# A change to a kernel

A Trainium2 kernel in raw Bass. Each change is traced through the code before it is run; then its result is given, and at the end why.

## The inputs

From the reference program:

~~~python
kernel_name = 'mk_vit_tower_d1_tok_img1024_r4_948af3'
~~~

The reference program's inputs, by name, type and shape:

~~~text
x: float32 [16, 3, 96, 96]
L0_tok_W: float32 [256, 768]
L0_tok_b: float32 [256]
L0_tok_cls_token: float32 [1, 1, 256]
L0_tok_pos_enc: float32 [1, 37, 256]
L0_attn_wq: float32 [256, 256]
L0_attn_wk: float32 [256, 256]
L0_attn_wv: float32 [256, 256]
L0_attn_wo: float32 [256, 256]
L0_ffn_gate_w: float32 [8, 256]
L0_ffn_w_gate: float32 [1024, 256]
L0_ffn_w_up: float32 [1024, 256]
L0_ffn_w_down: float32 [256, 1024]
L0_ffn_A1: float32 [8, 16, 256]
L0_ffn_B1: float32 [8, 1024, 16]
L0_ffn_A3: float32 [8, 16, 256]
L0_ffn_B3: float32 [8, 1024, 16]
L0_ffn_A2: float32 [8, 16, 1024]
L0_ffn_B2: float32 [8, 256, 16]
~~~

## The kernel

This version passes the check below. Parts that the changes do not touch are left out, as marked.

~~~python
from contextlib import ExitStack
import numpy as np
import concourse.bass as bass
from concourse import mybir
ALU = mybir.AluOpType
ACT = mybir.ActivationFunctionType
AX_X = mybir.AxisListType.X
F32 = mybir.dt.float32
F32R = mybir.dt.float32r
BF16 = mybir.dt.bfloat16
P = 128
IMAGES, CHANNELS, SIDE, PATCH = 16, 3, 96, 16
D = 256
F = 1024
EXPERTS, RANK = 8, 16
GRID = SIDE // PATCH
ROWS = GRID * GRID + 1
HALVES = 2
HALF_IMAGES = IMAGES // HALVES
GROUP_IMAGES = 3
GROUPS = -(-HALF_IMAGES // GROUP_IMAGES)
GR = GROUP_IMAGES * ROWS
GRE = GR + 1
HT = HALF_IMAGES * ROWS
HP = GROUPS * GR
HPE = HP + 1
KX = CHANNELS * PATCH * PATCH // P
KD = D // P
FT = F // P
# ... lines 30 to 37 left out
C_ORDER = C_SIN + ROWS
C_ALL = C_ORDER + EXPERTS * EXPERTS
M_QK = 0
M_A13 = M_QK + KD * 4 * P
M_GATE = M_A13 + KD * 2 * P
M_B2 = M_GATE + KD * EXPERTS
M_ALL = M_B2 + KD * P
T_UP = 0
T_B13 = T_UP + 2 * KD * P
T_A2 = T_B13 + 2 * P
# ... lines 48 to 53 stand in the diff
    ctx = ExitStack()
    with ctx:
        def sb(name, shape, dt=F32, where=ctx):
            return where.enter_context(nc.sbuf_tensor(name, shape, dt))
        def pair(name, cols, where=ctx):
            return [sb(f"{name}_{part}", [P, cols], F32R, where) for part in ("hi", "lo")]
        def sem(name):
            return ctx.enter_context(nc.semaphore(name))
        def as_f32(ap):
            return ap.bitcast(F32)
# ... lines 64 to 67 left out
        small = pair("small", M_ALL)
        vo = pair("vo", KD * D)
        resid = [sb(f"resid{h}", [GR, GROUPS, D]) for h in range(HALVES)]
        xnorm = sb("xnorm", [GR, GROUPS, D])
        xT = [pair(f"xT{h}", KD * HPE) for h in range(HALVES)]
        stats = sb("stats", [GR, GROUPS, 6])
        moments = sb("moments", [GR, GROUPS, 2])
        spread = sb("spread", [GR, GROUPS])
        minus_half = sb("minus_half", [GR, GROUPS])
# ... lines 77 to 80 left out
        neg_top = sb("neg_top", [GR, GROUPS])
# ... lines 82 to 95 left out
        weight = sb("weight", [P, 2, HT])
        slot_in = sb("slot_in", [P, 2, 2, HT])
        slot_inr = pair("slot_inr", 4 * HT)
        act_ring = sb("act_ring", [P, 2, 2, HT])
# ... lines 100 to 112 left out
        ffn = [pair(f"ffn{t}", T_ALL) for t in range(FT // 2)]
# ... lines 114 to 118 left out
        bank = [ctx.enter_context(nc.psum_tensor(f"bank{i}", [P, 512], F32)) for i in range(8)]
# ... lines 120 to 141 left out
        s_rows, s_ident, s_pads, s_mhalf = sem("table_summed"), sem("ident_bf_ready"), sem("pads_cleared"), sem("minus_half_ready")
        tok_mm, resid_ready = sem("tok_mm"), sem("resid_ready")
        vo_mm, vo_hi, vo_lo = sem("vo_mm"), sem("vo_hi_ready"), sem("vo_lo_ready")
        stats_ready, moments_ready, spread_ready = sem("stats_ready"), sem("moments_ready"), sem("spread_ready")
        rstd_ready, xnorm_ready = sem("rstd_ready"), sem("xnorm_ready")
        xT_mm, xT_hi, xT_lo = sem("xT_mm"), sem("xT_hi_ready"), sem("xT_lo_ready")
        qk_mm, rot_read, rot_ready = sem("qk_mm"), sem("rot_read"), sem("rot_ready")
# ... lines 149 to 151 left out
        s_mm, s_masked, s_top, s_negtop = sem("scores_mm"), sem("scores_masked"), sem("top_ready"), sem("neg_top_ready")
        p_ready, inv_ready = sem("probs_ready"), sem("inv_total_ready")
        pT_mm, pT_hi, pT_lo, pv_mm = sem("pT_mm"), sem("pT_hi_ready"), sem("pT_lo_ready"), sem("pv_mm")
        h2_ready = sem("h2_ready")
        gate_mm, ranks_mm, logits_ready = sem("gate_mm"), sem("ranks_mm"), sem("logits_ready")
# ... lines 157 to 159 left out
        mask_mm, mask_ready = sem("mask_mm"), sem("mask_ready")
        weight_mm, weight_ready = sem("weight_mm"), sem("weight_ready")
        slot_masked, slot_in_ready, slot_hi, slot_lo = (sem("slot_masked"), sem("slot_in_ready"), sem("slot_hi_ready"),
                                                        sem("slot_lo_ready"))
        gate1_mm, up1_mm, gate2_mm, up2_mm = sem("gate1_mm"), sem("up1_mm"), sem("gate2_mm"), sem("up2_mm")
        silu1, silu2, act1, act2 = sem("silu1_done"), sem("silu2_done"), sem("act1_done"), sem("act2_done")
        actw, act_hi, act_lo = sem("act_weighted"), sem("act_hi_ready"), sem("act_lo_ready")
        mixed, mix_hi, mix_lo = sem("mixed"), sem("mix_hi_ready"), sem("mix_lo_ready")
        down_mm = sem("down_mm")
# ... lines 169 to 192 stand in the diff
            return bank[(2, 6)[h] + s]
        def weight_bank(h, s):
            return bank[(4, 6)[h] + s]
        def logit_psum(h):
            return rank_bank(h, 1)[0:GR, HT:HT + GROUPS * EXPERTS]
# ... lines 198 to 201 left out
        def _(sp):
            for i, name in enumerate(NAMES):
# ... lines 204 to 206 left out
                slot, src, _parts = load_at[name]
# ... lines 208 to 214 left out
        def _(pool):
            def inv_std(n):
# ... lines 217 to 219 left out
                nc.gpsimd.tensor_tensor(rstd[:], spread[:], minus_half[:], ALU.pow).then_inc(rstd_ready, 1)
            def lo_part(name):
                pool.wait_ge(hi_done, NAMES.index(name) + 1)
                slot, _src, (hi, lo) = load_at[name]
                nc.gpsimd.tensor_tensor(lo, slot, as_f32(hi), ALU.subtract).then_inc(lo_done[name], 1)
            def rotated_queries(h):
                pool.wait_ge(rot_read, 8 * h + 4)
# ... lines 227 to 232 stand in the diff
                    pool.wait_ge(mix_lo, n - 1)
                nc.gpsimd.tensor_tensor(mix_ring[:, n % 2, :], act_ring[:, n % 2, 0, :],
                                        act_ring[:, n % 2, 1, :], ALU.add).then_inc(mixed, 1)
            nc.gpsimd.memset(minus_half[:], -0.5).then_inc(s_mhalf, 1)
            pool.wait_ge(s_mhalf, 1)
            for i in range(3):
                lo_part(f"w{i}")
            lo_part("valout")
            pool.wait_ge(tok_mm, GROUPS)
            for i in range(4):
                for part in qk:
                    last = nc.gpsimd.memset(as_f32(part[:, i * HPE + HT:(i + 1) * HPE]), 0.0)
# ... lines 245 to 267 stand in the diff
                slot, _src, (hi, _lo) = load_at[name]
                nc.scalar.activation(hi, slot, ACT.Copy).then_inc(hi_done, 1)
            def xT_hi_part(n):
                act.wait_ge(xT_mm, n + 1)
                for k in range(KD):
                    nc.scalar.activation(xT[n % 2][0][:, k * HPE:k * HPE + HP], xT_bank(n, k)[:, 0:HP],
                                         ACT.Copy).then_inc(xT_hi, 1)
# ... lines 275 to 280 left out
            def qk_hi_part(h, s):
                if h and s == 0:
                    act.wait_ge(s_mm, h)
                for parity in range(2):
                    if s == 0:
                        act.wait_ge(rot_ready_q, 2 * h + parity + 1)
                    else:
                        act.wait_ge(rot_ready, 2 * h + parity + 1)
                    at = (2 * parity + s) * HPE
                    nc.scalar.activation(qk[0][:, at:at + HT], rot[s][2 * parity][:], ACT.Copy).then_inc(qk_hi, 1)
            def exp_scores(h):
                act.wait_ge(s_negtop, h + 1)
                if h:
                    act.wait_ge(inv_ready, h)
                for g in range(GROUPS):
                    nc.scalar.activation(scores[:, g, :], scores[:, g, :], ACT.Exp, bias=neg_top[:, g:g + 1],
                                         scale=SCORE_SCALE, accum_out=total[:, g:g + 1]).then_inc(p_ready, 1)
            def pT_hi_part(h):
                act.wait_ge(pT_mm, h + 1)
                if h:
                    act.wait_ge(pv_mm, h)
# ... lines 302 to 310 stand in the diff
                act.wait_ge(gap_ready, h + 1)
                nc.scalar.activation(gap_tanh[:], gap[:], ACT.Tanh, scale=0.5).then_inc(tanh_ready, 1)
            def mask_copy(h):
                act.wait_ge(mask_mm, h + 1)
                for s in range(2):
                    nc.scalar.activation(mask[h][:, s, :], mask_bank(h, s)[:, 0:HT], ACT.Copy).then_inc(mask_ready, 1)
            def weight_copy(h):
                act.wait_ge(weight_mm, h + 1)
                if h:
                    act.wait_ge(actw, FT)
# ... lines 321 to 331 stand in the diff
                    if n >= 2:
                        act.wait_ge(mixed, n - 1)
# ... lines 334 to 340 stand in the diff
                if n >= 2:
                    act.wait_ge(down_mm, n - 1)
                nc.scalar.activation(actr[n % 2][0][:], act_ring[:, n % 2, :, :].rearrange("p s t -> p (s t)"),
                                     ACT.Copy).then_inc(act_hi, 1)
                act.wait_ge(mixed, n + 1)
                nc.scalar.activation(mixr[n % 2][0][:], mix_ring[:, n % 2, :], ACT.Copy).then_inc(mix_hi, 1)
# ... lines 347 to 349 left out
            def y_copy(h):
                act.wait_ge(y_mm, h + 1)
                nc.scalar.activation(yT[:, 0, :], y_bank(h, 0)[:, 0:HT], ACT.Copy).then_inc(y_act, 1)
            for name in NAMES[:NAMES.index("x1_0")]:
                hi_part(name)
            act.wait_ge(vo_mm, 1)
            nc.scalar.activation(vo[0][:], vo_bank[:, :], ACT.Copy).then_inc(vo_hi, 1)
            for i in range(3):
                hi_part(f"x1_{i}")
# ... lines 359 to 403 stand in the diff
                    y_copy(0)
            low_hi_part(1)
            y_copy(1)
        @block.vector
        def _(dve):
# ... lines 409 to 412 left out
                dve.wait_ge(s_chain, chain[0])
            def lo_part(name):
# ... lines 415 to 427 stand in the diff
                    dve.wait_ge(stats_ready, GROUPS * n + g + 1)
                    nc.vector.bn_aggr(moments[:, g, :], stats[:, g, :]).then_inc(moments_ready, 1)
            def normalise(h, n):
                dve.wait_ge(rstd_ready, n + 1)
                if n:
                    dve.wait_ge(xT_mm, n)
                for g in range(GROUPS):
                    last = nc.vector.tensor_scalar(xnorm[:, g, :], resid[h][:, g, :], moments[:, g, 0:1],
                                                   rstd[:, g:g + 1], ALU.subtract, ALU.mult)
                last.then_inc(xnorm_ready, 1)
            def embed_rows(h):
                for g in range(GROUPS):
# ... lines 440 to 445 stand in the diff
                    at = slice(k * HPE, k * HPE + HP)
                    nc.vector.tensor_tensor(xT[n % 2][1][:, at], xT_bank(n, k)[:, 0:HP],
                                            as_f32(xT[n % 2][0][:, at]), ALU.subtract).then_inc(xT_lo, 1)
# ... lines 449 to 461 left out
            def qk_lo_part(h, s):
                for parity in range(2):
                    dve.wait_ge(qk_hi, 4 * h + 2 * s + parity + 1)
                    at = (2 * parity + s) * HPE
                    nc.vector.tensor_tensor(qk[1][:, at:at + HT], rot[s][2 * parity][:],
                                            as_f32(qk[0][:, at:at + HT]), ALU.subtract).then_inc(qk_lo, 1)
            def v_lo_part(h):
                dve.wait_ge(v_hi, GROUPS * (h + 1))
                for g in range(GROUPS):
                    at = slice(g * D, (g + 1) * D)
                    nc.vector.tensor_tensor(val[1][0:GR, at], v_bank(h, g), as_f32(val[0][0:GR, at]),
                                            ALU.subtract).then_inc(v_lo, 1)
            def mask_scores(h):
                dve.wait_ge(s_mm, h + 1)
                if h:
                    dve.wait_ge(pT_mm, h)
                nc.vector.tensor_tensor(scores[:], score_bank(h)[0:GR, 0:GROUPS * GRE].rearrange("p (g t) -> p g t", t=GRE),
                                        cst[0:GR, C_MASK:C_MASK + GRE].unsqueeze(1).to_broadcast([GR, GROUPS, GRE]),
                                        ALU.add).then_inc(s_masked, 1)
# ... lines 481 to 486 stand in the diff
                if h:
                    dve.wait_ge(h2_ready, GROUPS * h)
                nc.vector.reciprocal(inv_total[:], total[:]).then_inc(inv_ready, 1)
            def pT_lo_part(h):
                dve.wait_ge(pT_hi, h + 1)
                nc.vector.tensor_tensor(probsT[1][0:GR, :], pT_bank(h)[0:GR, 0:HP], as_f32(probsT[0][0:GR, :]),
                                        ALU.subtract).then_inc(pT_lo, 1)
            def add_attention(h):
                dve.wait_ge(pv_mm, h + 1)
                dve.wait_ge(inv_ready, h + 1)
                for g in range(GROUPS):
# ... lines 498 to 503 stand in the diff
                dve.wait_ge(logits_ready, h + 1)
                all_pairs = [GR, GROUPS, EXPERTS, EXPERTS]
                nc.vector.tensor_reduce(best[:, 0, :], logits[:], AX_X, ALU.max).then_inc(s_chain, 1)
                chain[0] += 1
                link(nc.vector.tensor_tensor(versus[:], logits[:].unsqueeze(2).to_broadcast(all_pairs),
                                             logits[:].unsqueeze(3).to_broadcast(all_pairs), ALU.subtract))
                order = cst[0:GR, C_ORDER:C_ORDER + EXPERTS * EXPERTS]
# ... lines 511 to 514 left out
                link(nc.vector.scalar_tensor_tensor(out=second[:], in0=place[:], scalar=1.0, in1=logits[:],
                                                    op0=ALU.is_equal, op1=ALU.mult))
# ... lines 517 to 519 left out
                nc.vector.tensor_tensor(gap[:], best[:, 0, :], best[:, 1, :], ALU.subtract).then_inc(gap_ready, 1)
                if h:
                    dve.wait_ge(mask_mm, h)
                for s in range(2):
                    nc.vector.tensor_scalar(chosen_x[:, s], place[:].unsqueeze(3).to_broadcast([GR, GROUPS, EXPERTS, RANK]),
                                            float(s), LORA_SCALE, ALU.is_equal, ALU.mult).then_inc(chosen_ready, 1)
                dve.wait_ge(tanh_ready, h + 1)
                for s, sign in enumerate((0.5, -0.5)):
                    nc.vector.tensor_scalar(slot_w[:, s, :], gap_tanh[:], sign, 0.5, ALU.mult, ALU.add).then_inc(s_chain, 1)
                chain[0] += 2
                dve.wait_ge(s_chain, chain[0])
                if h:
# ... lines 532 to 552 stand in the diff
                    dve.wait_ge(up1_mm, n + 1)
                else:
# ... lines 555 to 567 stand in the diff
                dve.wait_ge(act_hi, n + 1)
                nc.vector.tensor_tensor(actr[n % 2][1][:], act_ring[:, n % 2, :, :].rearrange("p s t -> p (s t)"),
                                        as_f32(actr[n % 2][0][:]), ALU.subtract).then_inc(act_lo, 1)
                dve.wait_ge(mix_hi, n + 1)
                nc.vector.tensor_tensor(mixr[n % 2][1][:], mix_ring[:, n % 2, :], as_f32(mixr[n % 2][0][:]),
# ... lines 573 to 579 stand in the diff
                    nc.vector.tensor_tensor(low[:, s, :], low_bank[s][:, 0:HT], mask[h][:, s, :],
                                            ALU.mult).then_inc(low_masked, 1)
# ... lines 582 to 585 left out
            def low_lo_part(h):
                dve.wait_ge(low_hi, h + 1)
                nc.vector.tensor_tensor(lowr[1][:], low_sum, as_f32(lowr[0][:]), ALU.subtract).then_inc(low_lo, 1)
            def y_copy(h):
                dve.wait_ge(y_mm, h + 1)
                nc.vector.tensor_copy(yT[:, 1, :], y_bank(h, 1)[:, 0:HT]).then_inc(y_dve, 1)
            for i in range(3):
                lo_part(f"x0_{i}")
            dve.wait_ge(s_table, 16)
# ... lines 595 to 660 stand in the diff
                    y_copy(0)
            low_sums(1)
# ... lines 663 to 665 left out
        def _(pe):
            def product(dst, w, x, start, stop, open_bank=False):
                nc.tensor.matmul(dst, w[0], x[0], start=start, stop=False, skip_group_check=open_bank)
                nc.tensor.matmul(dst, w[0], x[1], start=False, stop=False, skip_group_check=open_bank)
                return nc.tensor.matmul(dst, w[1], x[0], start=False, stop=stop, skip_group_check=open_bank)
            def cols(parts, a, b, rows=P):
                return [p[0:rows, a:b] for p in parts]
# ... lines 673 to 675 left out
            def embedding(h, tiles):
                for k in tiles:
# ... lines 678 to 689 stand in the diff
                    for k in range(KD):
                        last = product(vo_bank[:, m * D:(m + 1) * D], cols(valout, k * D + m * P, k * D + (m + 1) * P),
                                       cols(valout, (KD + k) * D, (KD + k + 1) * D), k == 0, k == KD - 1)
                last.then_inc(vo_mm, 1)
# ... lines 694 to 708 stand in the diff
                                                   xnorm[:, g, k * P:(k + 1) * P], ident[0:GR, 0:GR])
                last.then_inc(xT_mm, 1)
            def queries_keys(h, s):
                split("qk_w")
                pe.wait_ge(xT_lo, KD * (h + 1))
# ... lines 714 to 721 stand in the diff
                        last = product(rope_bank(s, parity)[:, 0:HT], cols(small, at, at + P),
                                       cols(xT[h], k * HPE, k * HPE + HT), k == 0, k == KD - 1)
                last.then_inc(qk_mm, 1)
# ... lines 725 to 731 stand in the diff
                    for k in range(KD):
                        at = k * HPE + g * GR
                        last = product(v_bank(h, g), cols(xT[h], at, at + GR), cols(vo, k * D, (k + 1) * D),
                                       k == 0, k == KD - 1)
                last.then_inc(v_mm, 1)
            def score(h):
# ... lines 738 to 744 stand in the diff
                    for k in range(KD):
                        q, key = 2 * k * HPE + g * GR, (2 * k + 1) * HPE + g * GR
                        last = product(score_bank(h)[0:GR, g * GRE:(g + 1) * GRE], cols(qk, q, q + GR),
                                       cols(qk, key, key + GRE), k == 0, k == KD - 1)
                last.then_inc(s_mm, 1)
            def transpose_probs(h):
                pe.wait_ge(p_ready, GROUPS * (h + 1))
                for g in range(GROUPS):
                    last = nc.tensor.transpose(pT_bank(h)[0:GR, g * GR:(g + 1) * GR], scores[:, g, 0:GR],
                                               ident[0:GR, 0:GR])
                last.then_inc(pT_mm, 1)
            def weighted_values(h):
                pe.wait_ge(pT_lo, h + 1)
                pe.wait_ge(v_lo, GROUPS * (h + 1))
                if h:
                    pe.wait_ge(s_masked, h + 1)
                for g in range(GROUPS):
                    last = product(v_bank(h, g), cols(probsT, g * GR, (g + 1) * GR, GR),
                                   cols(val, g * D, (g + 1) * D, GR), True, True)
                last.then_inc(pv_mm, 1)
            def gates(h):
# ... lines 766 to 781 stand in the diff
                                       cols(x, k * HPE, k * HPE + HT), k == 0, k == KD - 1)
                last.then_inc(ranks_mm, 1)
            def spread_masks(h):
# ... lines 785 to 790 left out
                for s in range(2):
                    for g in range(GROUPS):
                        rows = group_rows(g)
                        last = nc.tensor.matmul(mask_bank(h, s)[:, g * GR:g * GR + rows],
# ... lines 795 to 797 left out
            def spread_weights(h):
                pe.wait_ge(slots_ready, h + 1)
                if h == 0:
                    pe.wait_ge(ranks_ready, 2)
                else:
                    pe.wait_ge(mask_ready, 2 * (h + 1))
                for s in range(2):
                    for g in range(GROUPS):
                        rows = group_rows(g)
                        last = nc.tensor.matmul(weight_bank(h, s)[:, g * GR:g * GR + rows], slot_wx[:, s, g, :],
                                                ident[0:GR, 0:rows], start=True, stop=True)
                last.then_inc(weight_mm, 1)
            def ffn_cols(t, at):
                return cols(ffn[t], at, at + P)
            def common(n, w):
# ... lines 813 to 838 stand in the diff
                for m in range(KD):
                    for g in range(GROUPS):
                        rows = group_rows(g)
                        nc.tensor.matmul(y_bank(h, m)[:, g * GR:g * GR + rows], resid[h][:, g, m * P:(m + 1) * P],
# ... lines 843 to 854 left out
            def down(n):
# ... lines 856 to 859 left out
                for m in range(KD):
                    last = product(y_bank(h, m)[:, 0:HT], ffn_cols(t, T_DOWN + m * P),
                                   cols(mixr[n % 2], 0, HT), False, False, True)
                last.then_inc(down_mm, 1)
            def low_out(h):
                pe.wait_ge(low_lo, h + 1)
                for m in range(KD):
# ... lines 867 to 882 stand in the diff
            queries_keys(1, 0)
# ... lines 884 to 896 stand in the diff
                    common(n, 1)
                    slot_part(n, 0, 0)
                    slot_part(n, 0, 1)
                elif 0 < n < NS:
                    common(n, 0)
# ... lines 902 to 904 left out
                if n < NS:
# ... lines 906 to 908 left out
                if n < NS:
                    slot_part(n, 1, 1)
# ... lines 911 to 928 stand in the diff
            low_out(1)
def kernel(x, L0_tok_W, L0_tok_b, L0_tok_cls_token, L0_tok_pos_enc, L0_attn_wq, L0_attn_wk, L0_attn_wv, L0_attn_wo,
# ... lines 931 to 936 left out
    def tiles(a):
# ... lines 938 to 985 left out
~~~

## The check

Each version is built for the chip and then run in the instruction-level simulator with its race detector on. The run must end, and the outputs must be finite and agree with the reference within bounds. A version can fail by a data race, a semaphore race, a deadlock, NaN or inf, wrong values, a read of memory that it has not written, or a refusal by the build. The simulator fills memory that was never written with NaN and refuses most reads of bytes that still belong to an earlier tile. The race detector takes semaphore waits and drains, with what follows from them, as order. Queue order serves between TensorE's matmuls and transposes, except in the row-tile case below; on another engine it does not order a compute instruction's write after an earlier compute instruction's read, whatever the distance. It also counts as data races, when nothing orders them, two engines on one PSUM bank and 32-partition quadrant, reads included; two matmuls from different row tiles of one tiling mode into one bank and quadrant; and two Pool instructions in which different Q7 cores both read or both write the same 16 partitions, the cores being counted from each operand's start partition. A wait on an engine's compute instruction covers its earlier compute instructions. Most reads of SBUF or PSUM bytes last written under another tensor's name are refused, padding included.

## Change 1, to the kernel above

~~~diff
--- before.py
+++ after.py
@@ -48,6 +48,7 @@
 T_DOWN = T_A2 + P
 T_ALL = T_DOWN + KD * P
 NS = HALVES * FT
+UP_PAIRS_FROM = FT + 3
 STAGES = 5
 STAGE = T_ALL
 def vit_block(nc, patches, embed_w, value_w, small_w, ffn_w, const, table, out):
@@ -169,24 +170,26 @@
         low_masked, low_ready, low_hi, low_lo = sem("low_masked"), sem("low_ready"), sem("low_hi_ready"), sem("low_lo_ready")
         y_mm, y_act, y_dve, s_out = sem("y_mm"), sem("y_act_copied"), sem("y_dve_copied"), sem("stored")
         s_chain = sem("dve_chain")
+        s_warm = sem("table_warm")
         ident = cst[:, C_ID:C_ID + P]
         def tok_psum(h, g):
-            return bank[g][0:GR, 0:D] if h == 0 else v_bank(0, g)
+            return bank[g][0:GR, 0:D] if h == 0 else bank[4 + g // 2][0:GR, (g % 2) * D:(g % 2) * D + D]
         vo_bank = bank[6]
-        up_gate, up_up = bank[0], bank[1]
+        def up_bank(n, w):
+            return bank[4 * (n % 2) * (n >= UP_PAIRS_FROM) + w]
         low_bank = bank[2:4]
         def y_bank(h, m):
             return bank[(4, 6)[h] + m]
         def xT_bank(n, k):
-            return bank[(0, 0, 0, 6)[n] + k]
+            return bank[(0, 4, 0, 6)[n] + k]
         def rope_bank(s, parity):
             return bank[(6, 2)[s] + parity]
         def v_bank(h, g):
-            return bank[(4, 6)[h] + g // 2][0:GR, (g % 2) * D:(g % 2) * D + D]
+            return bank[(0, 6)[h] + g // 2][0:GR, (g % 2) * D:(g % 2) * D + D]
         def score_bank(h):
-            return bank[(0, 6)[h]]
+            return bank[(2, 6)[h]]
         def pT_bank(h):
-            return bank[(1, 7)[h]]
+            return bank[(3, 7)[h]]
         def rank_bank(h, w):
             return bank[(4, 6)[h] + w]
         def mask_bank(h, s):
@@ -227,6 +230,11 @@
                 nc.gpsimd.tensor_tensor(rot[0][0][:], rot[0][0][:], rot[0][1][:], ALU.subtract).then_inc(rot_ready_q, 1)
                 nc.gpsimd.tensor_tensor(rot[0][2][:], rot[0][2][:], rot[0][3][:], ALU.add).then_inc(rot_ready_q, 1)
             def mix(n):
+                pool.wait_ge(act1, n + 1)
+                pool.wait_ge(act2, n + 1)
+                pool.wait_ge(weight_ready, 2 * (n // FT + 1))
+                at = act_ring[:, n % 2, :, :]
+                nc.gpsimd.tensor_tensor(at, at, weight[:], ALU.mult).then_inc(actw, 1)
                 pool.wait_ge(actw, n + 1)
                 if n >= 2:
                     pool.wait_ge(mix_hi, n - 1)
@@ -245,23 +253,27 @@
             last.then_inc(s_pads, 1)
             inv_std(0)
             lo_part("qk_w")
+            lo_part("rest_w")
             rotated_queries(0)
+            lo_part("ffn0")
+            lo_part("ffn1")
             inv_std(1)
-            lo_part("rest_w")
-            lo_part("ffn0")
+            lo_part("ffn2")
             inv_std(2)
+            lo_part("ffn3")
             rotated_queries(1)
-            lo_part("ffn1")
+            for t in range(4, FT):
+                lo_part(f"ffn{t}")
             for n in range(NS):
                 mix(n)
-                if n + 2 < FT:
-                    lo_part(f"ffn{n + 2}")
-                if n == 2:
+                if n == 0:
                     inv_std(3)
         @block.scalar
         def _(act):
             act.dma_start(table_sb[:], table).then_inc(s_table, 16)
             act.dma_start(cst[:], const).then_inc(s_const, 16)
+            act.wait_ge(s_mhalf, 1)
+            nc.scalar.activation(neg_top[:], minus_half[:], ACT.Exp).then_inc(s_warm, 1)
             def hi_part(name):
                 i = NAMES.index(name)
                 act.wait_ge(loaded[i % STAGES], 16 * (i // STAGES + 1))
@@ -302,9 +314,8 @@
                 nc.scalar.activation(probsT[0][0:GR, :], pT_bank(h)[0:GR, 0:HP], ACT.Copy).then_inc(pT_hi, 1)
             def ranks_copy(h):
                 act.wait_ge(ranks_mm, h + 1)
-                act.wait_ge(logits_ready, h + 1)
-                if h:
-                    act.wait_ge(slot_masked, 2 * h)
+                if h:
+                    act.wait_ge(slot_masked, h)
                 for w in range(2):
                     nc.scalar.activation(ranks[:, w, :], rank_bank(h, w)[:, 0:HT], ACT.Copy).then_inc(ranks_ready, 1)
             def gap_to_tanh(h):
@@ -321,11 +332,12 @@
                 for s in range(2):
                     nc.scalar.activation(weight[:, s, :], weight_bank(h, s)[:, 0:HT], ACT.Copy).then_inc(weight_ready, 1)
             def slot_hi_part(h):
-                act.wait_ge(slot_in_ready, h + 1)
                 if h:
                     act.wait_ge(up2_mm, FT)
-                nc.scalar.activation(slot_inr[0][:], slot_in[:].rearrange("p s w t -> p (s w t)"),
-                                     ACT.Copy).then_inc(slot_hi, 1)
+                for s in range(2):
+                    act.wait_ge(slot_in_ready, 2 * h + s + 1)
+                    nc.scalar.activation(slot_inr[0][:, 2 * s * HT:2 * (s + 1) * HT],
+                                         slot_in[:, s].rearrange("p w t -> p (w t)"), ACT.Copy).then_inc(slot_hi, 1)
             def silu(n, slot):
                 if slot == 0:
                     act.wait_ge(gate1_mm, n + 1)
@@ -334,7 +346,7 @@
                         act.wait_ge(act_lo, n - 1)
                 else:
                     act.wait_ge(gate2_mm, n + 1)
-                nc.scalar.activation(act_ring[:, n % 2, slot, :], up_gate[:, 0:HT],
+                nc.scalar.activation(act_ring[:, n % 2, slot, :], up_bank(n, 0)[:, 0:HT],
                                      ACT.Silu).then_inc((silu1, silu2)[slot], 1)
             def hi_parts(n):
                 act.wait_ge(actw, n + 1)
@@ -359,45 +371,52 @@
             hi_part("qk_w")
             xT_hi_part(0)
             hi_part("rest_w")
+            hi_part("ffn0")
             act.wait_ge(s_pads, 1)
             qk_hi_part(0, 0)
             qk_hi_part(0, 1)
             v_hi_part(0)
-            hi_part("ffn0")
+            hi_part("ffn1")
+            hi_part("ffn2")
             exp_scores(0)
             pT_hi_part(0)
+            hi_part("ffn3")
             xT_hi_part(1)
-            hi_part("ffn1")
+            hi_part("ffn4")
+            hi_part("ffn5")
             xT_hi_part(2)
-            qk_hi_part(1, 0)
-            qk_hi_part(1, 1)
             ranks_copy(0)
             gap_to_tanh(0)
+            mask_copy(0)
+            qk_hi_part(1, 0)
+            slot_hi_part(0)
+            qk_hi_part(1, 1)
             v_hi_part(1)
-            mask_copy(0)
-            slot_hi_part(0)
             weight_copy(0)
-            for n in range(NS):
+            hi_part("ffn6")
+            hi_part("ffn7")
+            exp_scores(1)
+            for n in range(NS + 1):
                 if n == FT:
                     slot_hi_part(1)
+                if n < NS:
+                    silu(n, 0)
+                if n >= 1:
+                    hi_parts(n - 1)
+                if n == FT:
                     weight_copy(1)
-                silu(n, 0)
-                silu(n, 1)
-                if n + 2 < FT:
-                    hi_part(f"ffn{n + 2}")
-                if n == 1:
-                    exp_scores(1)
-                elif n == 2:
+                if n < NS:
+                    silu(n, 1)
+                if n == 0:
                     pT_hi_part(1)
+                elif n == 3:
+                    xT_hi_part(3)
+                elif n == 4:
+                    ranks_copy(1)
                 elif n == 5:
-                    xT_hi_part(3)
+                    gap_to_tanh(1)
                 elif n == 6:
-                    ranks_copy(1)
-                elif n == 7:
                     mask_copy(1)
-                hi_parts(n)
-                if n == 6:
-                    gap_to_tanh(1)
                 elif n == FT + 1:
                     low_hi_part(0)
                 elif n == FT + 2:
@@ -415,13 +434,9 @@
                 dve.wait_ge(hi_done, NAMES.index(name) + 1)
                 slot, _src, (hi, lo) = load_at[name]
                 nc.vector.tensor_tensor(lo, slot, as_f32(hi), ALU.subtract).then_inc(lo_done[name], 1)
-            def moments_of(h, n):
-                for g in range(GROUPS):
-                    if n < 2:
-                        dve.wait_ge(resid_ready, GROUPS * h + g + 1)
-                    else:
-                        dve.wait_ge(h2_ready, GROUPS * h + g + 1)
-                    nc.vector.bn_stats(stats[:, g, :], resid[h][:, g, :]).then_inc(stats_ready, 1)
+            def stats_of(h, g):
+                nc.vector.bn_stats(stats[:, g, :], resid[h][:, g, :]).then_inc(stats_ready, 1)
+            def moments_of(n):
                 if n:
                     dve.wait_ge(xnorm_ready, n)
                 for g in range(GROUPS):
@@ -440,6 +455,11 @@
                     dve.wait_ge(tok_mm, GROUPS * h + (g + 1 if h == 0 else max(g + 1, 2)))
                     nc.vector.tensor_tensor(resid[h][:, g, :], tok_psum(h, g), table_sb[:, 0, :],
                                             ALU.add).then_inc(resid_ready, 1)
+                    if g:
+                        dve.wait_ge(resid_ready, GROUPS * h + g)
+                        stats_of(h, g - 1)
+                dve.wait_ge(resid_ready, GROUPS * (h + 1))
+                stats_of(h, GROUPS - 1)
             def xT_lo_part(n):
                 for k in range(KD):
                     dve.wait_ge(xT_hi, KD * n + k + 1)
@@ -481,6 +501,7 @@
                 dve.wait_ge(s_masked, h + 1)
                 nc.vector.tensor_reduce(top[:], scores[:], AX_X, ALU.max).then_inc(s_top, 1)
                 dve.wait_ge(s_top, h + 1)
+                dve.wait_ge(s_warm, 1)
                 nc.vector.tensor_scalar(neg_top[:], top[:], -SCORE_SCALE, None, ALU.mult).then_inc(s_negtop, 1)
             def inv_sums(h):
                 dve.wait_ge(p_ready, GROUPS * (h + 1))
@@ -498,6 +519,11 @@
                     nc.vector.scalar_tensor_tensor(out=resid[h][:, g, :], in0=v_bank(h, g),
                                                    scalar=inv_total[:, g:g + 1], in1=resid[h][:, g, :],
                                                    op0=ALU.mult, op1=ALU.add).then_inc(h2_ready, 1)
+                    if g:
+                        dve.wait_ge(h2_ready, GROUPS * h + g)
+                        stats_of(h, g - 1)
+                dve.wait_ge(h2_ready, GROUPS * (h + 1))
+                stats_of(h, GROUPS - 1)
             def choose(h):
                 dve.wait_ge(gate_mm, h + 1)
                 nc.vector.tensor_copy(logits[:].rearrange("p g e -> p (g e)"), logit_psum(h)).then_inc(logits_ready, 1)
@@ -532,21 +558,22 @@
                     dve.wait_ge(weight_mm, h)
                 nc.vector.tensor_copy(slot_wx[:], slot_w[:].unsqueeze(3).to_broadcast([GR, 2, GROUPS, P])).then_inc(slots_ready, 1)
             def slot_inputs(h):
-                dve.wait_ge(mask_ready, 2 * (h + 1))
                 dve.wait_ge(ranks_ready, 2 * (h + 1))
-                if h:
-                    dve.wait_ge(slot_lo, h)
                 for s in range(2):
+                    dve.wait_ge(mask_ready, 2 * h + s + 1)
                     nc.vector.tensor_tensor(slot_in[:, s, :, :], ranks[:],
                                             mask[h][:, s, :].unsqueeze(1).to_broadcast([P, 2, HT]),
-                                            ALU.mult).then_inc(slot_masked, 1)
-                dve.wait_ge(slot_masked, 2 * (h + 1))
+                                            ALU.mult).then_inc((slot_in_ready, slot_masked)[s], 1)
+                dve.wait_ge(slot_in_ready, 2 * h + 1)
+                dve.wait_ge(slot_masked, h + 1)
                 nc.vector.tensor_tensor(slot_in[:, 1, :, :], slot_in[:, 1, :, :], slot_in[:, 0, :, :],
                                         ALU.subtract).then_inc(slot_in_ready, 1)
             def slot_lo_part(h):
-                dve.wait_ge(slot_hi, h + 1)
-                nc.vector.tensor_tensor(slot_inr[1][:], slot_in[:].rearrange("p s w t -> p (s w t)"),
-                                        as_f32(slot_inr[0][:]), ALU.subtract).then_inc(slot_lo, 1)
+                for s in range(2):
+                    dve.wait_ge(slot_hi, 2 * h + s + 1)
+                    at = slice(2 * s * HT, 2 * (s + 1) * HT)
+                    nc.vector.tensor_tensor(slot_inr[1][:, at], slot_in[:, s].rearrange("p w t -> p (w t)"),
+                                            as_f32(slot_inr[0][:, at]), ALU.subtract).then_inc(slot_lo, 1)
             def gated(n, slot):
                 if slot == 0:
                     dve.wait_ge(silu1, n + 1)
@@ -555,13 +582,7 @@
                     dve.wait_ge(silu2, n + 1)
                     dve.wait_ge(up2_mm, n + 1)
                 at = act_ring[:, n % 2, slot, :]
-                nc.vector.tensor_tensor(at, up_up[:, 0:HT], at, ALU.mult).then_inc((act1, act2)[slot], 1)
-            def weighted(n):
-                dve.wait_ge(act1, n + 1)
-                dve.wait_ge(act2, n + 1)
-                dve.wait_ge(weight_ready, 2 * (n // FT + 1))
-                at = act_ring[:, n % 2, :, :]
-                nc.vector.tensor_tensor(at, at, weight[:], ALU.mult).then_inc(actw, 1)
+                nc.vector.tensor_tensor(at, up_bank(n, 1)[:, 0:HT], at, ALU.mult).then_inc((act1, act2)[slot], 1)
             def lo_parts(n):
                 if n >= 2:
                     dve.wait_ge(down_mm, n - 1)
@@ -573,7 +594,7 @@
                                         ALU.subtract).then_inc(mix_lo, 1)
             def low_sums(h):
                 dve.wait_ge(down_mm, FT * (h + 1))
-                dve.wait_ge(slot_lo, HALVES)
+                dve.wait_ge(slot_lo, 2 * HALVES)
                 if h:
                     dve.wait_ge(s_out, 16 * h)
                 for s in range(2):
@@ -595,66 +616,67 @@
             nc.vector.tensor_tensor(table_sb[:, 0, :], table_sb[:, 0, :], table_sb[:, 1, :], ALU.add).then_inc(s_rows, 1)
             dve.wait_ge(s_rows, 1)
             embed_rows(0)
-            moments_of(0, 0)
+            moments_of(0)
+            lo_part("x1_0")
+            normalise(0, 0)
             dve.wait_ge(vo_hi, 1)
             nc.vector.tensor_tensor(vo[1][:], vo_bank[:, :], as_f32(vo[0][:]), ALU.subtract).then_inc(vo_lo, 1)
-            for i in range(2):
-                lo_part(f"x1_{i}")
-            normalise(0, 0)
-            lo_part("x1_2")
+            lo_part("x1_1")
             dve.wait_ge(s_const, 16)
             nc.vector.tensor_copy(ident_bf[:], ident).then_inc(s_ident, 1)
             xT_lo_part(0)
+            lo_part("x1_2")
             rotate(0, 0)
             rotate(0, 1)
             rotated_keys(0)
-            embed_rows(1)
             qk_lo_part(0, 0)
             qk_lo_part(0, 1)
             v_lo_part(0)
             mask_scores(0)
-            moments_of(1, 1)
+            embed_rows(1)
+            moments_of(1)
             inv_sums(0)
             pT_lo_part(0)
             normalise(1, 1)
             add_attention(0)
-            moments_of(0, 2)
+            moments_of(2)
             xT_lo_part(1)
             normalise(0, 2)
             rotate(1, 0)
             xT_lo_part(2)
             rotate(1, 1)
+            choose(0)
             rotated_keys(1)
-            choose(0)
+            slot_inputs(0)
+            slot_lo_part(0)
             qk_lo_part(1, 0)
             qk_lo_part(1, 1)
-            slot_inputs(0)
-            slot_lo_part(0)
             v_lo_part(1)
-            for n in range(NS):
+            mask_scores(1)
+            for n in range(NS + 1):
                 if n == FT:
                     slot_lo_part(1)
-                gated(n, 0)
-                gated(n, 1)
-                weighted(n)
-                if n == 1:
-                    mask_scores(1)
-                elif n == 2:
+                if n < NS:
+                    gated(n, 0)
+                if n >= 1:
+                    lo_parts(n - 1)
+                if n < NS:
+                    gated(n, 1)
+                if n == 0:
                     inv_sums(1)
                     pT_lo_part(1)
+                elif n == 1:
+                    add_attention(1)
+                    moments_of(3)
+                elif n == 2:
+                    normalise(1, 3)
                 elif n == 3:
-                    add_attention(1)
-                    moments_of(1, 3)
+                    xT_lo_part(3)
                 elif n == 4:
-                    normalise(1, 3)
-                elif n == 5:
-                    xT_lo_part(3)
+                    choose(1)
                 elif n == 6:
-                    choose(1)
-                elif n == 7:
                     slot_inputs(1)
-                lo_parts(n)
-                if n == FT + 1:
+                elif n == FT + 1:
                     low_sums(0)
                     low_lo_part(0)
                 elif n == FT + 2:
@@ -678,12 +700,15 @@
                     if k % (KX // 3) == 0:
                         split(f"x{h}_{k // (KX // 3)}")
                         split(f"w{k // (KX // 3)}")
-                    for g in range(GROUPS):
-                        at = k * HP + g * GR
-                        last = product(tok_psum(h, g), cols(xhalf[h], at, at + GR),
-                                       cols(embed, k * D, (k + 1) * D), k == 0 and (h, g) != (1, 1), k == KX - 1, h == 1)
-                        if k == KX - 1:
-                            last.then_inc(tok_mm, 1)
+                order = [(k, g) for k in tiles for g in range(GROUPS)]
+                if h == 0 and KX - 1 in tiles:
+                    order = [(k, g) for g in range(GROUPS) for k in tiles]
+                for k, g in order:
+                    at = k * HP + g * GR
+                    last = product(tok_psum(h, g), cols(xhalf[h], at, at + GR),
+                                   cols(embed, k * D, (k + 1) * D), k == 0 and (h, g) != (1, 1), k == KX - 1, h == 1)
+                    if k == KX - 1:
+                        last.then_inc(tok_mm, 1)
             def value_out():
                 split("valout")
                 for m in range(KD):
@@ -694,15 +719,6 @@
             def transpose_rows(n):
                 pe.wait_ge(xnorm_ready, n + 1)
                 pe.wait_ge(s_const, 16)
-                if n == 0:
-                    pe.wait_ge(resid_ready, 2)
-                elif n == 1:
-                    pe.wait_ge(s_masked, 1)
-                    pe.wait_ge(pT_lo, 1)
-                elif n == 2:
-                    pe.wait_ge(xT_lo, 2 * KD)
-                else:
-                    pe.wait_ge(h2_ready, 2 * GROUPS)
                 for k in range(KD):
                     for g in range(GROUPS):
                         last = nc.tensor.transpose(xT_bank(n, k)[:, g * GR:(g + 1) * GR],
@@ -714,8 +730,11 @@
                 if h == 0:
                     pe.wait_ge(vo_lo, 1)
                     pe.wait_ge(resid_ready, GROUPS)
+                elif s == 0:
+                    pe.wait_ge(rot_read, 4)
                 else:
-                    pe.wait_ge(rot_read, 4 * s + 4)
+                    pe.wait_ge(s_masked, 1)
+                    pe.wait_ge(pT_lo, 1)
                 for parity in range(2):
                     for k in range(KD):
                         at = M_QK + (k * 4 + 2 * parity + s) * P
@@ -725,7 +744,7 @@
             def values(h):
                 pe.wait_ge(vo_lo, 1)
                 if h == 0:
-                    pe.wait_ge(resid_ready, 2 * GROUPS)
+                    pe.wait_ge(xT_lo, KD)
                 else:
                     pe.wait_ge(rot_read, 8 * h + 4)
                 for g in range(GROUPS):
@@ -738,7 +757,7 @@
                 pe.wait_ge(qk_lo, 4 * (h + 1))
                 pe.wait_ge(s_pads, 1)
                 if h == 0:
-                    pe.wait_ge(xT_lo, KD)
+                    pe.wait_ge(rot_read, 8)
                 else:
                     pe.wait_ge(v_lo, GROUPS * (h + 1))
                 for g in range(GROUPS):
@@ -766,16 +785,17 @@
                 split("rest_w")
                 pe.wait_ge(xT_lo, KD * (h + 3))
                 if h == 0:
-                    pe.wait_ge(h2_ready, GROUPS)
+                    pe.wait_ge(xT_lo, 2 * KD)
                 x = xT[h]
-                for w in (1, 0):
-                    if w == 0:
-                        for g in range(GROUPS):
-                            for k in range(KD):
-                                at, gt = k * HPE + g * GR, M_GATE + k * EXPERTS
-                                last = product(logit_psum(h)[:, g * EXPERTS:(g + 1) * EXPERTS], cols(x, at, at + GR),
-                                               cols(small, gt, gt + EXPERTS), k == 0, k == KD - 1)
-                        last.then_inc(gate_mm, 1)
+                for g in range(GROUPS):
+                    for k in range(KD):
+                        at, gt = k * HPE + g * GR, M_GATE + k * EXPERTS
+                        last = product(logit_psum(h)[:, g * EXPERTS:(g + 1) * EXPERTS], cols(x, at, at + GR),
+                                       cols(small, gt, gt + EXPERTS), k == 0, k == KD - 1)
+                last.then_inc(gate_mm, 1)
+                for w in range(2):
+                    if w == 1:
+                        pe.wait_ge(logits_ready, h + 1)
                     for k in range(KD):
                         at = M_A13 + (k * 2 + w) * P
                         last = product(rank_bank(h, w)[:, 0:HT], cols(small, at, at + P),
@@ -813,26 +833,24 @@
                 h, t = divmod(n, FT)
                 if n == 0:
                     pe.wait_ge(xT_lo, 3 * KD)
-                elif w == 0:
-                    pe.wait_ge(silu2, n)
+                elif n == UP_PAIRS_FROM:
+                    pe.wait_ge(y_act, 1)
+                    pe.wait_ge(y_dve, 1)
                 else:
-                    pe.wait_ge(act2, n)
+                    pe.wait_ge((silu2, act2)[w], n if n < UP_PAIRS_FROM else n - 1)
                 if h == 0 and w == 0:
                     split(f"ffn{t}")
                 for k in range(KD):
-                    product((up_gate, up_up)[w][:, 0:HT], ffn_cols(t, T_UP + (w * KD + k) * P),
+                    product(up_bank(n, w)[:, 0:HT], ffn_cols(t, T_UP + (w * KD + k) * P),
                             cols(xT[h], k * HPE, k * HPE + HT), k == 0, False)
             def slot_part(n, slot, w):
                 h, t = divmod(n, FT)
-                if slot == 0:
-                    if t == 0:
-                        pe.wait_ge(slot_lo, h + 1)
-                elif w == 0:
-                    pe.wait_ge(silu1, n + 1)
-                else:
-                    pe.wait_ge(act1, n + 1)
+                if t == 0 and w == 0:
+                    pe.wait_ge(slot_lo, 2 * h + slot + 1)
+                if slot == 1:
+                    pe.wait_ge((silu1, act1)[w], n + 1)
                 x = (2 * slot + w) * HT
-                product((up_gate, up_up)[w][:, 0:HT], ffn_cols(t, T_B13 + w * P), cols(slot_inr, x, x + HT),
+                product(up_bank(n, w)[:, 0:HT], ffn_cols(t, T_B13 + w * P), cols(slot_inr, x, x + HT),
                         False, True, slot == 1).then_inc(((gate1_mm, up1_mm), (gate2_mm, up2_mm))[slot][w], 1)
             def residual(h):
                 pe.wait_ge(weight_ready, 2 * (h + 1))
@@ -867,16 +885,18 @@
                     at = M_B2 + m * P
                     last = product(y_bank(h, m)[:, 0:HT], cols(small, at, at + P), cols(lowr, 0, HT), False, True, True)
                 last.then_inc(y_mm, 1)
-            embedding(0, range(KX))
+            embedding(0, range(0, 4))
+            embedding(0, range(4, KX))
             value_out()
-            embedding(1, range(0, 3))
+            embedding(1, range(0, 2))
             transpose_rows(0)
-            embedding(1, range(3, 4))
+            embedding(1, range(2, 3))
             queries_keys(0, 0)
             queries_keys(0, 1)
-            embedding(1, range(4, KX))
             values(0)
+            embedding(1, range(3, 5))
             score(0)
+            embedding(1, range(5, 6))
             transpose_probs(0)
             weighted_values(0)
             transpose_rows(1)
@@ -884,13 +904,14 @@
             queries_keys(1, 1)
             transpose_rows(2)
             gates(0)
+            common(0, 0)
+            spread_masks(0)
+            common(0, 1)
+            spread_weights(0)
             values(1)
-            common(0, 0)
-            common(0, 1)
-            spread_masks(0)
-            spread_weights(0)
             slot_part(0, 0, 0)
             slot_part(0, 0, 1)
+            score(1)
             for n in range(NS + 2):
                 if n < NS and n % FT == 0 and n > 0:
                     common(n, 0)
@@ -911,18 +932,15 @@
                 if n >= 2:
                     down(n - 2)
                 if n == 0:
-                    score(1)
-                elif n == 1:
                     transpose_probs(1)
+                    weighted_values(1)
                 elif n == 2:
-                    weighted_values(1)
-                elif n == 4:
                     transpose_rows(3)
+                elif n == 3:
+                    gates(1)
                 elif n == 5:
-                    gates(1)
+                    spread_masks(1)
                 elif n == 6:
-                    spread_masks(1)
-                elif n == 7:
                     spread_weights(1)
                 elif n == FT + 2:
                     low_out(0)
~~~

### Trace

1. Hunks in order.
- `UP_PAIRS_FROM = FT + 3` = 11 is added.
- `s_warm` is new. The banks of `xT_bank`, `v_bank`, `score_bank` and `pT_bank` move, and `up_bank(n, w)` replaces two fixed banks.
- Pool: `mix` takes over the weighting of `act_ring`; the `lo_part`/`inv_std` order changes.
- ACT: a warm-up Exp into `neg_top`; `ranks_copy` drops the `logits_ready` wait; `slot_hi_part` is split per slot; a new order, with `hi_parts` one trip late.
- DVE: `stats_of` is folded into the row loops; `slot_in_ready`/`slot_masked`/`slot_lo` are recounted; `weighted` is removed; a new order.
- PE: a new embedding order; waits move in `transpose_rows`, `queries_keys`, `values`, `score`; `gates` puts the logits first with a `logits_ready` wait inside; `common`/`slot_part` waits change; the schedule is moved.

2. Numbers: ROWS 37, GR 111, GROUPS 3, HT 296, HP 333, FT 8, NS 16, KD 2. Banks after the change:
- tok h0 0,1,2 and h1 4,4,5; xT 0/1, 4/5, 0/1, 6/7; rope 6,7 then 2,3
- v h0 0,0,1 and h1 6,6,7; score 2, 6; pT 3, 7
- rank 4,5 then 6,7; y 4,5 then 6,7

3. Warm-up: does the Exp into `neg_top` race with DVE's later write? ACT waits `s_mhalf` 1, and DVE has `dve.wait_ge(s_warm, 1)` before writing `neg_top`. Both tiles are [GR, GROUPS]. Ordered.

4. Stats: `embed_rows(1)` rewrites `stats` after `bn_aggr` of pass 0 read it on the same engine. `normalise(0, 0)` stands between with `rstd_ready` 1, which comes from Pool's `inv_std(0)`; its wait lines are left out, but `spread` has to derive from `moments`. `normalise(1, 1)` likewise precedes `add_attention(0)`. In `stats_of` each read of `resid` follows a `resid_ready` or `h2_ready` wait.

5. Early banks. `transpose_rows(0)` writes 0,1 after `xnorm_ready` 1, a DVE increment later than `embed_rows(0)`. `values(0)` reuses 0,1 after `xT_lo` 2. `score(0)` takes bank 2 after `rot_read` 8. `transpose_rows(1)` takes 4,5 after `xnorm_ready` 2, later than `embed_rows(1)`. `queries_keys(1, 1)` takes 2,3 after `s_masked` 1 and `pT_lo` 1. `transpose_rows(2)` takes 0,1 after `xnorm_ready` 3, behind `add_attention(0)`. All are covered by waits.

6. Embedding h=1 packs g=0 and g=1 in bank 4. Only (1,0) starts; (1,1) finds clear bits and overwrites, as the Trainium skill's PSUM page describes for `first_mm` on the first group of a bank. DVE's `max(g + 1, 2)` holds the read until both groups end.

7. Pool `mix`: the in-place multiply increments `actw`, then `pool.wait_ge(actw, n + 1)` precedes the add. Operands are in SBUF only. `weight_copy(1)` waits `actw` 8, and multiply 8 waits `weight_ready` 4. Closed.

8. Slot parts: `slot_lo` now reaches 2 per half. PE waits 1,2 for h=0 and 3,4 for h=1. `ranks_copy(1)` waits `slot_masked` 1, raised by the s=1 multiply, which covers s=0.

9. `up_bank`: n=11 uses 4,5 after `y_act` and `y_dve`; n=12 uses 0,1 and waits `silu2`/`act2` 11, that is trip 10; n=13 uses 4,5 and waits 12, that is trip 11. Counts match.

10. `gates(0)`: the logits go to bank 5 columns 296 to 319, then w=0 to bank 4, then `if w == 1: pe.wait_ge(logits_ready, h + 1)` before bank 5 is written again. DVE reaches `choose(0)` after `rotate(1, 1)`, which needs `qk_mm` work that PE queued earlier, and `xT_lo_part(2)`, which needs `transpose_rows(2)`, also earlier. So `logits_ready` 1 arrives while PE waits. It also protects banks 2,3 for `spread_masks(0)`.

11. `gates(1)`: can `logits_ready` 2 arrive? PE calls it at the end of trip 3 (`elif n == 3: gates(1)`), after `slot_part(3, 1, 1)` and `down(1)`. It issues the logits, raises `gate_mm` to 2, issues w=0, then waits for `logits_ready` 2.

12. The printed line that raises `logits_ready` is in `choose`: `nc.vector.tensor_copy(... logit_psum(h)).then_inc(logits_ready, 1)`. DVE calls `choose(1)` under `elif n == 4:`. In its trip 4 the calls before it are `gated(4, 0)`, `lo_parts(3)`, `gated(4, 1)`.

13. `gated(4, 1)` has `dve.wait_ge(up2_mm, n + 1)` = 5. The fifth `up2_mm` comes from `slot_part(4, 1, 1)`, which PE issues in trip 4 by the printed `slot_part(n, 1, 1)`. PE is still in trip 3, inside `gates(1)`. `gated(4, 0)`, with `up1_mm` 5, is most likely the earlier block, but its issuing line is left out and is not needed.

14. Is there an escape? Each engine runs its queue in order, and the matmuls of trip 4 stand after the wait in PE's program. `ranks_copy` no longer matters here, and DVE has no other `choose(1)`. Trips 0 to 3 do get through: `transpose_rows(3)` in PE trip 2 gets `xnorm_ready` 4 from DVE trip 2, with `inv_std(3)` behind `mix(0)`; `xT_lo` 8 comes in DVE trip 3. So PE stops at the `logits_ready` wait with the count at 1, and DVE stops in trip 4. In the old `gates` the logits came last with no wait inside, and `choose(1)` one trip later was harmless; the new inner wait turns that one-trip lag into a cycle.

15. Other places. `ffn0` to `ffn3` are converted early; `ffn4` onward only after `xT_hi_part(1)`, so after all embedding matmuls. The allocation lines are left out. Stage reuse (five slots): `ffn5` needs `lo_done` of `ffn0`, which Pool does before ACT reaches it. No cycle.

16. Weighing: no race was found in the moved banks before trip 3. The cycle PE `gates(1)` → DVE `choose(1)` → DVE `gated(4, 1)` → PE `slot_part(4, 1, 1)` holds on every schedule. The forecast is a deadlock.

Verdict before the run: it deadlocks (chance of passing: 3 in 100).

### Result

The version deadlocked.

~~~text
DeadlockException: Deadlock detected!
simulate(): machine quiescent with 17 timeline(s) still parked — deadlock:
  Core 0: DVE waits for ACT, ACT waits for PE, PE waits for DVE.
  Core 0: DVE is stuck at I-885 (EventSemaphore, just before kernel.py:585): silu1_done (Sem185) is 4 and must be >= 5. ACT I-448 (Activation, kernel.py:349) would add 1, but comes 1 instruction after I-447, where ACT is stuck; 11 more instructions would add to it.
  Core 0: ACT is stuck at I-447 (EventSemaphore, just before kernel.py:349): gate1_mm (Sem181) is 4 and must be >= 5. PE I-1695 (Matmult, kernel.py:692) would add 1, but comes 15 instructions after I-1678, where PE is stuck; 11 more instructions would add to it.
  Core 0: PE is stuck at I-1678 (Matmult, kernel.py:690): logits_ready (Sem167) is 1 and must be >= 2. DVE I-896 (TensorCopy, kernel.py:529) would add 1, but comes 7 instructions after I-885, 
~~~

## Trying a fix

Steps 10 to 14 of the trace found this cycle: PE's parked wait, `logits_ready` 1 of 2, is the one inside `gates(1)`. DVE's `silu1_done` 4 of 5 is in `gated(4, 0)`, ahead of `gated(4, 1)`; ACT's `gate1_mm` 4 of 5 links that back to PE's trip 4.

~~~diff
--- before.py
+++ after.py
@@ -937,5 +937,5 @@
                 elif n == 2:
                     transpose_rows(3)
-                elif n == 3:
+                elif n == 4:
                     gates(1)
                 elif n == 5:
~~~

PE now issues its trip-4 slot products before the inner wait, so DVE reaches `choose(1)` and raises `logits_ready` to 2. ACT's `ranks_copy(1)` in trip 4 and PE's `spread_masks(1)` in trip 5 still follow. `choose(1)` then waits for ACT's trip-5 tanh, which needs `gate2_mm` 6, likely issued before PE waits for `act1` 6. Later trips, never yet run, are the remaining risk; their printed counts close, so a pass is likely. Chance of passing: 85 in 100.

The patched version passed the check.

The run confirms that the one moved call ends the cycle, and the check finds no second fault; the patched version was not run on a chip. It cures the fault: the inner wait stays and no wait is added. It gives up the change's trip 3 for `gates(1)`, but in trip 4 the call is still one trip ahead of its old place in trip 5.

"Steps 10 to 14" should read 11 to 14: step 10 treats `gates(0)`, which completes. The place of `gate2_mm` 6 was a guess at left-out lines, marked "likely".

## Why change 1 failed

The run's message shows the rule: each engine stops at its unmet wait, so a wait can be met only if no engine needs work queued behind that wait to reach the increment.

Before the change `gates` wrote rank 1, then the logits in the same bank, then rank 0 in another bank. PE therefore needed no inner wait, and ACT's `ranks_copy` waited for `logits_ready` before it read.

A chip would hang as well (not run); the Trainium skill's hang page lists unsatisfiable semaphore waits as a cause.

The trace in hindsight. The trace's forecast was right, by the right cause; steps 11 to 14 decided it. One detail is false: step 14 says that in the old `gates` the logits came last, but they stood between rank 1 and rank 0; its point that no wait stood inside holds. DVE stopped sooner than step 16's link, in `gated(4, 0)`, with ACT inside the cycle; step 13 had called that call most likely the earlier block, though by its `up1_mm` wait and not by the `silu1` wait that stands first in it. Step 10's remark that the wait "also protects banks 2,3" rests on the left-out body of `rotate`; `mask_bank` itself is printed. Step 15 rests on left-out allocation lines. The patched version passed with one call moved and no bank changed, so the moved banks met no race there.

To carry over. When a wait is added or moved, or a call that holds one moves to another loop trip, compare the place where the waiting engine reaches it with the place where the raising engine reaches the increment, and check what the raising engine must first receive from the blocked queue, directly or through a third engine.
